# A change to a kernel

A Trainium2 kernel in Tile for eight cores. Each change is traced through the code before it is run; then its result is given, and at the end why.

## The inputs

From the reference program:

~~~python
kernel_name = 'mk_prb_d1_jaxref_r8_150ec5'
~~~

The reference program's inputs, by name, type and shape, before any split over the cores:

~~~text
L0_attn_X: bfloat16 [32, 256, 128]
L0_attn_Wq: bfloat16 [128, 128]
L0_attn_Wk: bfloat16 [128, 128]
L0_attn_Wv: bfloat16 [128, 128]
L0_attn_Wo: bfloat16 [128, 128]
L0_attn_We: bfloat16 [16, 128]
L0_ffn_gate_w: bfloat16 [8, 128]
L0_ffn_w1: bfloat16 [512, 8, 128]
L0_ffn_b1: bfloat16 [8, 512]
L0_ffn_w2: bfloat16 [128, 8, 512]
L0_ffn_b2: bfloat16 [8, 128]
~~~

## The kernel

This version passes the check below.

~~~python
import concourse.bass as bass
import concourse.tile as tile
from concourse import mybir
BF = mybir.dt.bfloat16
F32 = mybir.dt.float32
ALU = mybir.AluOpType
ACT = mybir.ActivationFunctionType
AX = mybir.AxisListType
NB, S, D, H, DK, DE = 4, 256, 128, 16, 8, 16
NT = NB * S // 128
E, F = 8, 512
SCALE = 1.0 / (DK ** 0.5)
def input_shard_spec():
    return {"L0_attn_X": (("core_a", "core_b", "hbm"), None, None)}
def kernel(tc, ins, outs):
    nc = tc.nc
    out = outs[0]
    X = ins["L0_attn_X"]
    with (
        tc.sbuf_pool(name="const", bufs=1) as cp,
        tc.sbuf_pool(name="work", bufs=3) as wp,
        tc.sbuf_pool(name="probs", bufs=4) as pp,
        tc.psum_pool(name="ps_s", bufs=2) as ps_s,
        tc.psum_pool(name="ps_o", bufs=1) as ps_o,
        tc.psum_pool(name="ps_m", bufs=2) as ps_m,
    ):
        x_sb = cp.tile([128, NT, D], BF, name="x_sb")
        Xv = X[:, :, :].rearrange("b (t p) d -> p (b t) d", p=128)
        nc.sync.dma_start(out=x_sb[:, 0:4, :], in_=Xv[:, 0:4, :])
        nc.scalar.dma_start(out=x_sb[:, 4:8, :], in_=Xv[:, 4:8, :])
        wnat = cp.tile([128, 4, D], BF, name="wnat")
        nc.sync.dma_start(out=wnat[:, 0, :], in_=ins["L0_attn_Wq"][:, :])
        nc.scalar.dma_start(out=wnat[:, 1, :], in_=ins["L0_attn_Wk"][:, :])
        wegn = cp.tile([24, D], BF, name="wegn")
        nc.sync.dma_start(out=wegn[0:16, :], in_=ins["L0_attn_We"][:, :])
        nc.sync.dma_start(out=wegn[16:24, :], in_=ins["L0_ffn_gate_w"][:, :])
        nc.scalar.dma_start(out=wnat[:, 2, :], in_=ins["L0_attn_Wv"][:, :])
        nc.sync.dma_start(out=wnat[:, 3, :], in_=ins["L0_attn_Wo"][:, :])
        b1n = cp.tile([E, F], BF, name="b1n")
        nc.sync.dma_start(out=b1n[:], in_=ins["L0_ffn_b1"][:, :])
        b2n = cp.tile([E, D], BF, name="b2n")
        nc.sync.dma_start(out=b2n[:], in_=ins["L0_ffn_b2"][:, :])
        w1n = cp.tile([128, 4, E, D], BF, name="w1n")
        nc.sync.dma_start(out=w1n[:], in_=ins["L0_ffn_w1"][:, :, :].rearrange("(c p) e d -> p c e d", p=128))
        w2n = cp.tile([128, E, F], BF, name="w2n")
        nc.sync.dma_start(out=w2n[:], in_=ins["L0_ffn_w2"][:, :, :])
        ident = cp.tile([128, 128], BF, name="ident")
        nc.gpsimd.memset(ident[:], 1.0)
        nc.gpsimd.affine_select(out=ident[:], in_=ident[:], pattern=[[-1, 128]], compare_op=ALU.is_equal,
                                fill=0.0, base=0, channel_multiplier=1)
        aq = cp.tile([128, H, 32], BF, name="aq")
        ak = cp.tile([128, H, 32], BF, name="ak")
        nc.gpsimd.memset(aq[:], 0.0)
        nc.gpsimd.memset(ak[:], 0.0)
        vaug = cp.tile([128, NT, H, DK + 1], BF, name="vaug")
        nc.gpsimd.memset(vaug[:, :, :, DK:DK + 1], 1.0)
        epsb = cp.tile([128, 1], F32, name="epsb")
        nc.gpsimd.memset(epsb[:], 1e-5)
        iota8 = cp.tile([128, E], F32, name="iota8")
        nc.gpsimd.iota(iota8[:], pattern=[[1, E]], base=0, channel_multiplier=0, allow_small_or_imprecise_dtypes=True)
        st = cp.tile([128, NT, 6], F32, name="st")
        mv = cp.tile([128, NT, 2], F32, name="mv")
        rstd = cp.tile([128, NT], F32, name="rstd")
        xn = cp.tile([128, NT, D], BF, name="xn")
        xnT = cp.tile([128, NT, 128], BF, name="xnT")
        for hf in range(2):
            ts = range(hf * 4, hf * 4 + 4)
            sl = slice(hf * 4, hf * 4 + 4)
            for t in ts:
                nc.vector.bn_stats(out=st[:, t, :], in_=x_sb[:, t, :])
                nc.vector.bn_aggr(out=mv[:, t, :], in_=st[:, t, :])
            nc.scalar.activation(out=rstd[:, sl], in_=mv[:, sl, 1], func=ACT.Sqrt, bias=epsb[:])
            nc.vector.reciprocal(out=rstd[:, sl], in_=rstd[:, sl])
            for t in ts:
                nc.vector.tensor_scalar(out=xn[:, t, :], in0=x_sb[:, t, :], scalar1=mv[:, t, 0:1],
                                        scalar2=rstd[:, t:t + 1], op0=ALU.subtract, op1=ALU.mult)
            tp = ps_m.tile([128, 4, 128], BF, name="tp")
            for i, t in enumerate(ts):
                nc.tensor.transpose(tp[:, i, :], xn[:, t, :], ident[:])
            nc.vector.tensor_copy(out=xnT[:, sl, :], in_=tp[:])
        wvT = cp.tile([128, D], BF, name="wvT")
        woT = cp.tile([128, D], BF, name="woT")
        gT = cp.tile([128, E], BF, name="gT")
        tw = ps_m.tile([128, 5, 128], BF, name="tw", tag="tp")
        nc.tensor.transpose(tw[:, 0, :], wnat[:, 0, :], ident[:])
        nc.tensor.transpose(tw[:, 1, :], wnat[:, 1, :], ident[:])
        nc.tensor.transpose(tw[:, 2, :], wnat[:, 2, :], ident[:])
        nc.tensor.transpose(tw[:, 3, :], wnat[:, 3, :], ident[:])
        nc.tensor.transpose(tw[:, 4, 0:24], wegn[:], ident[0:24, 0:24])
        nc.vector.tensor_copy(out=aq[:, :, 0:DK], in_=tw[:, 0, :].rearrange("p (h r) -> p h r", h=H))
        nc.vector.tensor_copy(out=ak[:, :, 0:DK], in_=tw[:, 1, :].rearrange("p (h r) -> p h r", h=H))
        nc.vector.tensor_scalar(out=aq[:, :, DK:DK + DE], in0=tw[:, 4:5, 0:DE].to_broadcast([128, H, DE]),
                                scalar1=0.1 / SCALE, scalar2=None, op0=ALU.mult)
        nc.vector.tensor_copy(out=ak[:, :, DK:DK + DE], in_=tw[:, 4:5, 0:DE].to_broadcast([128, H, DE]))
        nc.vector.tensor_copy(out=wvT[:], in_=tw[:, 2, :])
        nc.vector.tensor_copy(out=woT[:], in_=tw[:, 3, :])
        nc.vector.tensor_copy(out=gT[:], in_=tw[:, 4, DE:DE + E])
        lg_ps = ps_m.tile([128, NT, E], F32, name="lg_ps", tag="tp")
        for t in range(NT):
            nc.tensor.matmul(lg_ps[:, t, :], lhsT=xnT[:, t, :], rhs=gT[:], start=True, stop=True)
        lg = cp.tile([128, NT, E], F32, name="lg")
        nc.vector.tensor_copy(out=lg[:], in_=lg_ps[:])
        mx = cp.tile([128, NT, 8], F32, name="mx")
        mi = cp.tile([128, NT, 8], mybir.dt.uint32, name="mi")
        for t in range(NT):
            nc.vector.max(out=mx[:, t, :], in_=lg[:, t, :])
            nc.vector.max_index(out=mi[:, t, :], in_max=mx[:, t, :], in_values=lg[:, t, :])
        mif = cp.tile([128, NT, 2], F32, name="mif")
        nc.vector.tensor_copy(out=mif[:], in_=mi[:, :, 0:2])
        ex = cp.tile([128, NT, E], F32, name="ex")
        nc.vector.tensor_tensor(out=ex[:], in0=mx[:], in1=mx[:, :, 0:1].to_broadcast([128, NT, E]), op=ALU.subtract)
        nc.scalar.activation(out=ex[:], in_=ex[:], func=ACT.Exp)
        pr = cp.tile([128, NT, 2], F32, name="pr")
        sm = cp.tile([128, NT], F32, name="sm")
        nc.vector.tensor_reduce(out=sm[:], in_=ex[:], axis=AX.X, op=ALU.add)
        nc.vector.reciprocal(out=sm[:], in_=sm[:])
        nc.vector.tensor_tensor(out=pr[:], in0=ex[:, :, 0:2], in1=sm[:].unsqueeze(2).to_broadcast([128, NT, 2]), op=ALU.mult)
        oh1 = cp.tile([128, NT, E], F32, name="oh1")
        oh2 = cp.tile([128, NT, E], F32, name="oh2")
        io = iota8[:].unsqueeze(1).to_broadcast([128, NT, E])
        nc.vector.tensor_tensor(out=oh1[:], in0=io, in1=mif[:, :, 0:1].to_broadcast([128, NT, E]), op=ALU.is_equal)
        nc.vector.tensor_tensor(out=oh2[:], in0=io, in1=mif[:, :, 1:2].to_broadcast([128, NT, E]), op=ALU.is_equal)
        nc.vector.tensor_tensor(out=oh1[:], in0=oh1[:], in1=pr[:, :, 0:1].to_broadcast([128, NT, E]), op=ALU.mult)
        nc.vector.tensor_tensor(out=oh2[:], in0=oh2[:], in1=pr[:, :, 1:2].to_broadcast([128, NT, E]), op=ALU.mult)
        gate = cp.tile([128, NT, E], F32, name="gate")
        nc.vector.tensor_tensor(out=gate[:], in0=oh1[:], in1=oh2[:], op=ALU.add)
        gateb = cp.tile([128, NT, E], BF, name="gateb")
        nc.vector.tensor_copy(out=gateb[:], in_=gate[:])
        gateT = cp.tile([E, NT, 128], BF, name="gateT")
        gt_ps = ps_m.tile([E, NT, 128], BF, name="gt_ps", tag="tp")
        for t in range(NT):
            nc.tensor.transpose(gt_ps[:, t, :], gateb[:, t, :], ident[:])
        nc.vector.tensor_copy(out=gateT[:], in_=gt_ps[:])
        for hf in range(2):
            vp = ps_m.tile([128, 4, D], F32, name="vp", tag="tp")
            for i in range(4):
                nc.tensor.matmul(vp[:, i, :], lhsT=xnT[:, hf * 4 + i, :], rhs=wvT[:], start=True, stop=True)
            nc.vector.tensor_copy(out=vaug[:, hf * 4:hf * 4 + 4, :, 0:DK],
                                  in_=vp[:].rearrange("p t (h r) -> p t h r", h=H))
        acc = cp.tile([128, NT, D], F32, name="acc")
        qk = cp.tile([128, NB, 4, 2, S], BF, name="qk")
        for b in range(NB):
            av = ps_o.tile([128, 2, H, DK + 1], F32, name="av")
            for g in range(4):
                qp = ps_m.tile([128, 2, S], F32, name="qp", tag="tp")
                rhs = xnT[:, 2 * b:2 * b + 2, :].rearrange("p t q -> p (t q)")
                nc.tensor.matmul(qp[:, 0, :], lhsT=aq[:, 4 * g:4 * g + 4, :].rearrange("p h r -> p (h r)"), rhs=rhs, start=True, stop=True)
                nc.tensor.matmul(qp[:, 1, :], lhsT=ak[:, 4 * g:4 * g + 4, :].rearrange("p h r -> p (h r)"), rhs=rhs, start=True, stop=True)
                nc.vector.tensor_copy(out=qk[:, b, g, :, :], in_=qp[:])
                for jp in range(2):
                    sp = ps_s.tile([128, 2, 2, S], F32, name="sp")
                    for kt in range(2):
                        for jj in range(2):
                            j = jp * 2 + jj
                            nc.tensor.matmul(sp[:, jj, kt, :], lhsT=qk[32 * j:32 * j + 32, b, g, 1, kt * 128:kt * 128 + 128],
                                             rhs=qk[32 * j:32 * j + 32, b, g, 0, :], start=True, stop=True)
                    pt = pp.tile([128, 2, 2, S], BF, name="pt")
                    nc.scalar.activation(out=pt[:], in_=sp[:], func=ACT.Exp, scale=SCALE)
                    for jj in range(2):
                        h = 4 * g + jp * 2 + jj
                        for qt in range(2):
                            for kt in range(2):
                                nc.tensor.matmul(av[:, qt, h, :], lhsT=pt[:, jj, kt, qt * 128:qt * 128 + 128],
                                                 rhs=vaug[:, 2 * b + kt, h, :], start=(kt == 0), stop=(kt == 1))
            rc = wp.tile([128, 2, H], F32, name="rc")
            nc.vector.reciprocal(out=rc[:], in_=av[:, :, :, DK])
            on = wp.tile([128, 2, H, DK], BF, name="on")
            nc.vector.tensor_tensor(out=on[:], in0=av[:, :, :, 0:DK], in1=rc[:].unsqueeze(3).to_broadcast([128, 2, H, DK]), op=ALU.mult)
            ot_ps = ps_m.tile([128, 2, 128], BF, name="ot_ps", tag="tp")
            for qt in range(2):
                nc.tensor.transpose(ot_ps[:, qt, :], on[:, qt, :, :].rearrange("p h r -> p (h r)"), ident[:])
            ot = wp.tile([128, 2, 128], BF, name="ot")
            nc.vector.tensor_copy(out=ot[:], in_=ot_ps[:])
            fin = ps_m.tile([128, 2, D], F32, name="fin", tag="tp")
            for qt in range(2):
                nc.tensor.matmul(fin[:, qt, :], lhsT=ot[:, qt, :], rhs=woT[:], start=True, stop=False)
                nc.tensor.matmul(fin[:, qt, :], lhsT=gateT[:, 2 * b + qt, :], rhs=b2n[:], start=False, stop=True)
            nc.vector.tensor_tensor(out=acc[:, 2 * b:2 * b + 2, :], in0=fin[:], in1=x_sb[:, 2 * b:2 * b + 2, :], op=ALU.add)
        b1T = cp.tile([128, 4, E], F32, name="b1T")
        b1p = ps_m.tile([128, 4, E], BF, name="b1p", tag="tp")
        for c in range(4):
            nc.tensor.transpose(b1p[:, c, :], b1n[:, c * 128:c * 128 + 128], ident[0:E, 0:E])
        nc.vector.tensor_copy(out=b1T[:], in_=b1p[:])
        w1T = cp.tile([128, E, F], BF, name="w1T")
        w2T = cp.tile([128, E, 4, D], BF, name="w2T")
        for e in range(E):
            t1 = ps_m.tile([128, 2, 4, 128], BF, name="t1", tag="tp")
            for c in range(4):
                nc.tensor.transpose(t1[:, 0, c, :], w1n[:, c, e, :], ident[:])
                nc.tensor.transpose(t1[:, 1, c, :], w2n[:, e, c * 128:c * 128 + 128], ident[:])
            nc.vector.tensor_copy(out=w1T[:, e, :], in_=t1[:, 0, :, :].rearrange("p c f -> p (c f)"))
            nc.vector.tensor_copy(out=w2T[:, e, :, :], in_=t1[:, 1, :, :])
        for e in range(E):
            hT = wp.tile([128, 4, NT, 128], BF, name="hT", bufs=2)
            for c in range(4):
                hp = ps_s.tile([128, NT, 128], F32, name="hp", tag="sp")
                for hf in range(2):
                    nc.tensor.matmul(hp[:, hf * 4:hf * 4 + 4, :].rearrange("p t q -> p (t q)"), lhsT=w1T[:, e, c * 128:c * 128 + 128],
                                     rhs=xnT[:, hf * 4:hf * 4 + 4, :].rearrange("p t q -> p (t q)"), start=True, stop=True)
                nc.scalar.activation(out=hT[:, c, :, :], in_=hp[:], func=ACT.Gelu_apprx_tanh, bias=b1T[:, c, e:e + 1])
            for t in range(NT):
                yp = ps_m.tile([128, D], F32, name="yp", tag="tp")
                for c in range(4):
                    nc.tensor.matmul(yp[:], lhsT=hT[:, c, t, :], rhs=w2T[:, e, c, :], start=(c == 0), stop=(c == 3))
                nc.vector.scalar_tensor_tensor(out=acc[:, t, :], in0=yp[:], scalar=gate[:, t, e:e + 1], in1=acc[:, t, :],
                                               op0=ALU.mult, op1=ALU.add)
        ob = cp.tile([128, NT, D], BF, name="ob")
        nc.vector.tensor_copy(out=ob[:], in_=acc[:])
        every = cp.tile([128, 8, NT * D], BF, name="every")
        with tc.collective(replica_groups=[list(range(8))], shared_outs=[every[:]], sems=1) as cc:
            (recv,) = cc.sems
            cc.remote_dma_broadcast_einops(every[:], ob[:].rearrange("p t d -> p (t d)"), remote_sem=recv, repeat="R p f -> S p R f")
            cc.wait_inc(recv, 16, acquire=[every[:]])
        for r in range(8):
            eng = nc.sync if r % 2 == 0 else nc.scalar
            eng.dma_start(out=out[4 * r:4 * r + 4, :, :].rearrange("b (t p) d -> p (b t) d", p=128),
                          in_=every[:, r, :].rearrange("p (t d) -> p t d", d=D))
~~~

## The check

Each version is built for the chip and then run in the instruction-level simulator with its race detector on. The run must end, and the outputs must be finite and agree with the reference within bounds. A version can fail by a data race, a semaphore race, a deadlock, NaN or inf, wrong values, a read of memory that it has not written, or a refusal by the build. The simulator fills memory that was never written with NaN and refuses most reads of bytes that still belong to an earlier tile. Tile gives a tile its slot at its first write; tiles of one tag take their slots in the order in which the code first writes them, while other ready work may be reordered; a deadlock over slots is found when the kernel is built. The race detector takes semaphore waits and drains, with what follows from them, as order. Queue order serves between TensorE's matmuls and transposes, except in the row-tile case below; on another engine it does not order a compute instruction's write after an earlier compute instruction's read, whatever the distance. It also counts as data races, when nothing orders them, two engines on one PSUM bank and 32-partition quadrant, reads included; two matmuls from different row tiles of one tiling mode into one bank and quadrant; and two Pool instructions in which different Q7 cores both read or both write the same 16 partitions, the cores being counted from each operand's start partition. A wait on an engine's compute instruction covers its earlier compute instructions. Most reads of SBUF or PSUM bytes last written under another tensor's name are refused, padding included.

## Change 1, to the kernel above

~~~diff
--- before.py
+++ after.py
@@ -1,152 +1,144 @@
 import concourse.bass as bass
 import concourse.tile as tile
 from concourse import mybir
+from concourse.libnrt import ArmIdentity
+from concourse.kernels.custom_comms.operand import get_peer_info
 BF = mybir.dt.bfloat16
 F32 = mybir.dt.float32
+I32 = mybir.dt.int32
+U32 = mybir.dt.uint32
 ALU = mybir.AluOpType
 ACT = mybir.ActivationFunctionType
 AX = mybir.AxisListType
+ENG = mybir.EngineType
 NB, S, D, H, DK, DE = 4, 256, 128, 16, 8, 16
 NT = NB * S // 128
 E, F = 8, 512
 SCALE = 1.0 / (DK ** 0.5)
+HT = NT // 2
+BLK = 32
+NSC = 10
+NBK = NSC * 128 // BLK
+EW = 2 * F
 def input_shard_spec():
-    return {"L0_attn_X": (("core_a", "core_b", "hbm"), None, None)}
+    ax = ("core_a", "core_b", "hbm")
+    return {"L0_attn_X": (ax, None, None), "L0_ffn_w1": (None, ax, None),
+            "L0_ffn_w2": (None, ax, None), "L0_ffn_b1": (ax, None)}
 def kernel(tc, ins, outs):
     nc = tc.nc
     out = outs[0]
     X = ins["L0_attn_X"]
+    phys = {ArmIdentity(i, n=128).logical: ArmIdentity(i, n=128).pa for i in range(128)}
     with (
         tc.sbuf_pool(name="const", bufs=1) as cp,
         tc.sbuf_pool(name="work", bufs=3) as wp,
-        tc.sbuf_pool(name="probs", bufs=4) as pp,
+        tc.sbuf_pool(name="probs", bufs=5) as pp,
+        tc.tile_pool(name="dram", bufs=1, space=bass.MemoryType.DRAM) as dp,
         tc.psum_pool(name="ps_s", bufs=2) as ps_s,
         tc.psum_pool(name="ps_o", bufs=1) as ps_o,
-        tc.psum_pool(name="ps_m", bufs=2) as ps_m,
+        tc.psum_pool(name="ps_m", bufs=3) as ps_m,
     ):
-        x_sb = cp.tile([128, NT, D], BF, name="x_sb")
-        Xv = X[:, :, :].rearrange("b (t p) d -> p (b t) d", p=128)
-        nc.sync.dma_start(out=x_sb[:, 0:4, :], in_=Xv[:, 0:4, :])
-        nc.scalar.dma_start(out=x_sb[:, 4:8, :], in_=Xv[:, 4:8, :])
-        wnat = cp.tile([128, 4, D], BF, name="wnat")
-        nc.sync.dma_start(out=wnat[:, 0, :], in_=ins["L0_attn_Wq"][:, :])
-        nc.scalar.dma_start(out=wnat[:, 1, :], in_=ins["L0_attn_Wk"][:, :])
-        wegn = cp.tile([24, D], BF, name="wegn")
-        nc.sync.dma_start(out=wegn[0:16, :], in_=ins["L0_attn_We"][:, :])
-        nc.sync.dma_start(out=wegn[16:24, :], in_=ins["L0_ffn_gate_w"][:, :])
-        nc.scalar.dma_start(out=wnat[:, 2, :], in_=ins["L0_attn_Wv"][:, :])
-        nc.sync.dma_start(out=wnat[:, 3, :], in_=ins["L0_attn_Wo"][:, :])
-        b1n = cp.tile([E, F], BF, name="b1n")
-        nc.sync.dma_start(out=b1n[:], in_=ins["L0_ffn_b1"][:, :])
-        b2n = cp.tile([E, D], BF, name="b2n")
-        nc.sync.dma_start(out=b2n[:], in_=ins["L0_ffn_b2"][:, :])
-        w1n = cp.tile([128, 4, E, D], BF, name="w1n")
-        nc.sync.dma_start(out=w1n[:], in_=ins["L0_ffn_w1"][:, :, :].rearrange("(c p) e d -> p c e d", p=128))
-        w2n = cp.tile([128, E, F], BF, name="w2n")
-        nc.sync.dma_start(out=w2n[:], in_=ins["L0_ffn_w2"][:, :, :])
-        ident = cp.tile([128, 128], BF, name="ident")
-        nc.gpsimd.memset(ident[:], 1.0)
-        nc.gpsimd.affine_select(out=ident[:], in_=ident[:], pattern=[[-1, 128]], compare_op=ALU.is_equal,
-                                fill=0.0, base=0, channel_multiplier=1)
-        aq = cp.tile([128, H, 32], BF, name="aq")
-        ak = cp.tile([128, H, 32], BF, name="ak")
-        nc.gpsimd.memset(aq[:], 0.0)
-        nc.gpsimd.memset(ak[:], 0.0)
-        vaug = cp.tile([128, NT, H, DK + 1], BF, name="vaug")
-        nc.gpsimd.memset(vaug[:, :, :, DK:DK + 1], 1.0)
-        epsb = cp.tile([128, 1], F32, name="epsb")
-        nc.gpsimd.memset(epsb[:], 1e-5)
-        iota8 = cp.tile([128, E], F32, name="iota8")
-        nc.gpsimd.iota(iota8[:], pattern=[[1, E]], base=0, channel_multiplier=0, allow_small_or_imprecise_dtypes=True)
-        st = cp.tile([128, NT, 6], F32, name="st")
-        mv = cp.tile([128, NT, 2], F32, name="mv")
-        rstd = cp.tile([128, NT], F32, name="rstd")
-        xn = cp.tile([128, NT, D], BF, name="xn")
-        xnT = cp.tile([128, NT, 128], BF, name="xnT")
-        for hf in range(2):
-            ts = range(hf * 4, hf * 4 + 4)
-            sl = slice(hf * 4, hf * 4 + 4)
-            for t in ts:
-                nc.vector.bn_stats(out=st[:, t, :], in_=x_sb[:, t, :])
-                nc.vector.bn_aggr(out=mv[:, t, :], in_=st[:, t, :])
-            nc.scalar.activation(out=rstd[:, sl], in_=mv[:, sl, 1], func=ACT.Sqrt, bias=epsb[:])
-            nc.vector.reciprocal(out=rstd[:, sl], in_=rstd[:, sl])
-            for t in ts:
-                nc.vector.tensor_scalar(out=xn[:, t, :], in0=x_sb[:, t, :], scalar1=mv[:, t, 0:1],
-                                        scalar2=rstd[:, t:t + 1], op0=ALU.subtract, op1=ALU.mult)
-            tp = ps_m.tile([128, 4, 128], BF, name="tp")
-            for i, t in enumerate(ts):
-                nc.tensor.transpose(tp[:, i, :], xn[:, t, :], ident[:])
-            nc.vector.tensor_copy(out=xnT[:, sl, :], in_=tp[:])
-        wvT = cp.tile([128, D], BF, name="wvT")
-        woT = cp.tile([128, D], BF, name="woT")
-        gT = cp.tile([128, E], BF, name="gT")
-        tw = ps_m.tile([128, 5, 128], BF, name="tw", tag="tp")
-        nc.tensor.transpose(tw[:, 0, :], wnat[:, 0, :], ident[:])
-        nc.tensor.transpose(tw[:, 1, :], wnat[:, 1, :], ident[:])
-        nc.tensor.transpose(tw[:, 2, :], wnat[:, 2, :], ident[:])
-        nc.tensor.transpose(tw[:, 3, :], wnat[:, 3, :], ident[:])
-        nc.tensor.transpose(tw[:, 4, 0:24], wegn[:], ident[0:24, 0:24])
-        nc.vector.tensor_copy(out=aq[:, :, 0:DK], in_=tw[:, 0, :].rearrange("p (h r) -> p h r", h=H))
-        nc.vector.tensor_copy(out=ak[:, :, 0:DK], in_=tw[:, 1, :].rearrange("p (h r) -> p h r", h=H))
-        nc.vector.tensor_scalar(out=aq[:, :, DK:DK + DE], in0=tw[:, 4:5, 0:DE].to_broadcast([128, H, DE]),
-                                scalar1=0.1 / SCALE, scalar2=None, op0=ALU.mult)
-        nc.vector.tensor_copy(out=ak[:, :, DK:DK + DE], in_=tw[:, 4:5, 0:DE].to_broadcast([128, H, DE]))
-        nc.vector.tensor_copy(out=wvT[:], in_=tw[:, 2, :])
-        nc.vector.tensor_copy(out=woT[:], in_=tw[:, 3, :])
-        nc.vector.tensor_copy(out=gT[:], in_=tw[:, 4, DE:DE + E])
-        lg_ps = ps_m.tile([128, NT, E], F32, name="lg_ps", tag="tp")
-        for t in range(NT):
-            nc.tensor.matmul(lg_ps[:, t, :], lhsT=xnT[:, t, :], rhs=gT[:], start=True, stop=True)
-        lg = cp.tile([128, NT, E], F32, name="lg")
-        nc.vector.tensor_copy(out=lg[:], in_=lg_ps[:])
-        mx = cp.tile([128, NT, 8], F32, name="mx")
-        mi = cp.tile([128, NT, 8], mybir.dt.uint32, name="mi")
-        for t in range(NT):
-            nc.vector.max(out=mx[:, t, :], in_=lg[:, t, :])
-            nc.vector.max_index(out=mi[:, t, :], in_max=mx[:, t, :], in_values=lg[:, t, :])
-        mif = cp.tile([128, NT, 2], F32, name="mif")
-        nc.vector.tensor_copy(out=mif[:], in_=mi[:, :, 0:2])
-        ex = cp.tile([128, NT, E], F32, name="ex")
-        nc.vector.tensor_tensor(out=ex[:], in0=mx[:], in1=mx[:, :, 0:1].to_broadcast([128, NT, E]), op=ALU.subtract)
-        nc.scalar.activation(out=ex[:], in_=ex[:], func=ACT.Exp)
-        pr = cp.tile([128, NT, 2], F32, name="pr")
-        sm = cp.tile([128, NT], F32, name="sm")
-        nc.vector.tensor_reduce(out=sm[:], in_=ex[:], axis=AX.X, op=ALU.add)
-        nc.vector.reciprocal(out=sm[:], in_=sm[:])
-        nc.vector.tensor_tensor(out=pr[:], in0=ex[:, :, 0:2], in1=sm[:].unsqueeze(2).to_broadcast([128, NT, 2]), op=ALU.mult)
-        oh1 = cp.tile([128, NT, E], F32, name="oh1")
-        oh2 = cp.tile([128, NT, E], F32, name="oh2")
-        io = iota8[:].unsqueeze(1).to_broadcast([128, NT, E])
-        nc.vector.tensor_tensor(out=oh1[:], in0=io, in1=mif[:, :, 0:1].to_broadcast([128, NT, E]), op=ALU.is_equal)
-        nc.vector.tensor_tensor(out=oh2[:], in0=io, in1=mif[:, :, 1:2].to_broadcast([128, NT, E]), op=ALU.is_equal)
-        nc.vector.tensor_tensor(out=oh1[:], in0=oh1[:], in1=pr[:, :, 0:1].to_broadcast([128, NT, E]), op=ALU.mult)
-        nc.vector.tensor_tensor(out=oh2[:], in0=oh2[:], in1=pr[:, :, 1:2].to_broadcast([128, NT, E]), op=ALU.mult)
-        gate = cp.tile([128, NT, E], F32, name="gate")
-        nc.vector.tensor_tensor(out=gate[:], in0=oh1[:], in1=oh2[:], op=ALU.add)
-        gateb = cp.tile([128, NT, E], BF, name="gateb")
-        nc.vector.tensor_copy(out=gateb[:], in_=gate[:])
-        gateT = cp.tile([E, NT, 128], BF, name="gateT")
-        gt_ps = ps_m.tile([E, NT, 128], BF, name="gt_ps", tag="tp")
-        for t in range(NT):
-            nc.tensor.transpose(gt_ps[:, t, :], gateb[:, t, :], ident[:])
-        nc.vector.tensor_copy(out=gateT[:], in_=gt_ps[:])
-        for hf in range(2):
-            vp = ps_m.tile([128, 4, D], F32, name="vp", tag="tp")
-            for i in range(4):
-                nc.tensor.matmul(vp[:, i, :], lhsT=xnT[:, hf * 4 + i, :], rhs=wvT[:], start=True, stop=True)
-            nc.vector.tensor_copy(out=vaug[:, hf * 4:hf * 4 + 4, :, 0:DK],
-                                  in_=vp[:].rearrange("p t (h r) -> p t h r", h=H))
-        acc = cp.tile([128, NT, D], F32, name="acc")
-        qk = cp.tile([128, NB, 4, 2, S], BF, name="qk")
-        for b in range(NB):
-            av = ps_o.tile([128, 2, H, DK + 1], F32, name="av")
-            for g in range(4):
+        wall = cp.tile([128, E, EW], BF, name="wall")
+        every = cp.tile([128, 8, NB, 2 * D], BF, name="every")
+        wallf = wall[:].rearrange("p e f -> p (e f)")
+        with (
+            tc.collective(replica_groups=[list(range(8))], shared_outs=[wall[:], every[:]], sems=3) as cc,
+        ):
+          with tc.manual_schedule(engines={ENG.Activation}):
+            x_sb = cp.tile([128, NT, D], BF, name="x_sb")
+            Xv = X[:, :, :].rearrange("b (p t) d -> p b (t d)", t=2)
+            xb = x_sb[:].rearrange("p (b t) d -> p b (t d)", t=2)
+            nc.sync.dma_start(out=xb[:, 0:2, :], in_=Xv[:, 0:2, :])
+            nc.scalar.dma_start(out=xb[:, 2:4, :], in_=Xv[:, 2:4, :])
+            wnat = cp.tile([128, 4, D], BF, name="wnat")
+            wegn = cp.tile([24, D], BF, name="wegn")
+            nc.sync.dma_start(out=wnat[:, 0, :], in_=ins["L0_attn_Wq"][:, :])
+            nc.scalar.dma_start(out=wnat[:, 1, :], in_=ins["L0_attn_Wk"][:, :])
+            nc.sync.dma_start(out=wegn[0:16, :], in_=ins["L0_attn_We"][:, :])
+            nc.scalar.dma_start(out=wegn[16:24, :], in_=ins["L0_ffn_gate_w"][:, :])
+            w1n = cp.tile([128, 4, D], BF, name="w1n")
+            nc.sync.dma_start(out=w1n[:], in_=ins["L0_ffn_w1"][:, :, :].rearrange("(c p) e d -> p (c e) d", p=128))
+            w2n = cp.tile([128, F], BF, name="w2n")
+            nc.scalar.dma_start(out=w2n[:], in_=ins["L0_ffn_w2"][:, :, :].rearrange("d e f -> d (e f)"))
+            mine = cp.tile([128, EW], BF, name="mine")
+            nc.sync.dma_start(out=mine[127:128, 0:F], in_=ins["L0_ffn_b1"][:, :])
+            nc.sync.dma_start(out=wnat[:, 2, :], in_=ins["L0_attn_Wv"][:, :])
+            nc.sync.dma_start(out=wnat[:, 3, :], in_=ins["L0_attn_Wo"][:, :])
+            b2n = cp.tile([E, D], BF, name="b2n")
+            nc.sync.dma_start(out=b2n[:], in_=ins["L0_ffn_b2"][:, :])
+            epsb = cp.tile([128, 1], F32, name="epsb")
+            nc.vector.memset(epsb[:], 1e-5)
+            ident = cp.tile([128, 128], BF, name="ident")
+            nc.gpsimd.memset(ident[:], 1.0)
+            nc.gpsimd.affine_select(out=ident[:], in_=ident[:], pattern=[[-1, 128]], compare_op=ALU.is_equal,
+                                    fill=0.0, base=0, channel_multiplier=1)
+            aq = cp.tile([128, H, 32], BF, name="aq")
+            ak = cp.tile([128, H, 32], BF, name="ak")
+            nc.vector.memset(aq[:], 0.0)
+            nc.vector.memset(ak[:], 0.0)
+            vaug = cp.tile([128, NT, H, DK + 1], BF, name="vaug")
+            nc.gpsimd.memset(vaug[:, :, :, DK:DK + 1], 1.0)
+            iota8 = cp.tile([128, E], F32, name="iota8")
+            nc.gpsimd.iota(iota8[:], pattern=[[1, E]], base=0, channel_multiplier=0, allow_small_or_imprecise_dtypes=True)
+            iob = cp.tile([128, NBK], F32, name="iob")
+            nc.gpsimd.iota(iob[:], pattern=[[BLK, NBK]], base=0, channel_multiplier=0, allow_small_or_imprecise_dtypes=True)
+            ones = cp.tile([128, 128], BF, name="ones")
+            nc.gpsimd.memset(ones[:], 1.0)
+            su = cp.tile([128, 128], BF, name="su")
+            nc.gpsimd.affine_select(out=su[:], in_=ones[:], pattern=[[1, 128]], compare_op=ALU.is_gt,
+                                    fill=0.0, base=0, channel_multiplier=-1)
+            tri = cp.tile([128, E, E], F32, name="tri")
+            nc.gpsimd.memset(tri[:], float(BLK))
+            nc.gpsimd.affine_select(out=tri[:], in_=tri[:], pattern=[[1, E], [-1, E]], compare_op=ALU.is_gt,
+                                    fill=0.0, base=0, channel_multiplier=0)
+            zt = cp.tile([128, NSC * D], BF, name="zt")
+            nc.gpsimd.memset(zt[:], 0.0)
+            Xs = [dp.tile([128 * NSC, D], BF, name=f"Xs{h}") for h in range(2)]
+            Ys = [dp.tile([128 * NSC, D], BF, name=f"Ys{h}") for h in range(2)]
+            for h in range(2):
+                nc.gpsimd.dma_start(out=Xs[h][:, :].rearrange("(p s) d -> p (s d)", p=128), in_=zt[:])
+            st = cp.tile([128, NT, 6], F32, name="st")
+            mv = cp.tile([128, NT, 2], F32, name="mv")
+            rstd = cp.tile([128, NT], F32, name="rstd")
+            xn = cp.tile([128, NT, D], BF, name="xn")
+            xnT = cp.tile([128, NT, 128], BF, name="xnT")
+            for hf in range(2):
+                ts = range(hf * 4, hf * 4 + 4)
+                sl = slice(hf * 4, hf * 4 + 4)
+                for t in ts:
+                    nc.vector.bn_stats(out=st[:, t, :], in_=x_sb[:, t, :])
+                    nc.vector.bn_aggr(out=mv[:, t, :], in_=st[:, t, :])
+                nc.scalar.activation(out=rstd[:, sl], in_=mv[:, sl, 1], func=ACT.Sqrt, bias=epsb[:])
+                nc.vector.reciprocal(out=rstd[:, sl], in_=rstd[:, sl])
+                for t in ts:
+                    nc.vector.tensor_scalar(out=xn[:, t, :], in0=x_sb[:, t, :], scalar1=mv[:, t, 0:1],
+                                            scalar2=rstd[:, t:t + 1], op0=ALU.subtract, op1=ALU.mult)
+                tp = ps_m.tile([128, 4, 128], BF, name="tp")
+                for i, t in enumerate(ts):
+                    nc.tensor.transpose(tp[:, i, :], xn[:, t, :], ident[:])
+                nc.vector.tensor_copy(out=xnT[:, sl, :], in_=tp[:])
+            wvT = cp.tile([128, D], BF, name="wvT")
+            woT = cp.tile([128, D], BF, name="woT")
+            gT = cp.tile([128, E], BF, name="gT")
+            tw = ps_m.tile([128, 5, 128], BF, name="tw", tag="tp")
+            nc.tensor.transpose(tw[:, 0, :], wnat[:, 0, :], ident[:])
+            nc.tensor.transpose(tw[:, 1, :], wnat[:, 1, :], ident[:])
+            nc.tensor.transpose(tw[:, 4, 0:24], wegn[:], ident[0:24, 0:24])
+            nc.vector.tensor_copy(out=gT[:], in_=tw[:, 4, DE:DE + E])
+            nc.vector.tensor_copy(out=aq[:, :, 0:DK], in_=tw[:, 0, :].rearrange("p (h r) -> p h r", h=H))
+            nc.vector.tensor_copy(out=ak[:, :, 0:DK], in_=tw[:, 1, :].rearrange("p (h r) -> p h r", h=H))
+            nc.vector.tensor_scalar(out=aq[:, :, DK:DK + DE], in0=tw[:, 4:5, 0:DE].to_broadcast([128, H, DE]),
+                                    scalar1=0.1 / SCALE, scalar2=None, op0=ALU.mult)
+            nc.vector.tensor_copy(out=ak[:, :, DK:DK + DE], in_=tw[:, 4:5, 0:DE].to_broadcast([128, H, DE]))
+            qk = cp.tile([128, NB, 4, 2, S], BF, name="qk")
+            def emit_qk(b, g):
                 qp = ps_m.tile([128, 2, S], F32, name="qp", tag="tp")
                 rhs = xnT[:, 2 * b:2 * b + 2, :].rearrange("p t q -> p (t q)")
                 nc.tensor.matmul(qp[:, 0, :], lhsT=aq[:, 4 * g:4 * g + 4, :].rearrange("p h r -> p (h r)"), rhs=rhs, start=True, stop=True)
                 nc.tensor.matmul(qp[:, 1, :], lhsT=ak[:, 4 * g:4 * g + 4, :].rearrange("p h r -> p (h r)"), rhs=rhs, start=True, stop=True)
                 nc.vector.tensor_copy(out=qk[:, b, g, :, :], in_=qp[:])
+            def emit_s(b, g):
+                pts = []
                 for jp in range(2):
                     sp = ps_s.tile([128, 2, 2, S], F32, name="sp")
                     for kt in range(2):
@@ -156,62 +148,230 @@
                                              rhs=qk[32 * j:32 * j + 32, b, g, 0, :], start=True, stop=True)
                     pt = pp.tile([128, 2, 2, S], BF, name="pt")
                     nc.scalar.activation(out=pt[:], in_=sp[:], func=ACT.Exp, scale=SCALE)
+                    pts.append(pt)
+                return pts
+            avs = {}
+            def emit_av(b, g, pts):
+                if g == 0:
+                    avs[b] = ps_o.tile([128, 2, H, DK + 1], F32, name="av")
+                av = avs[b]
+                for jp in range(2):
                     for jj in range(2):
                         h = 4 * g + jp * 2 + jj
                         for qt in range(2):
                             for kt in range(2):
-                                nc.tensor.matmul(av[:, qt, h, :], lhsT=pt[:, jj, kt, qt * 128:qt * 128 + 128],
+                                nc.tensor.matmul(av[:, qt, h, :], lhsT=pts[jp][:, jj, kt, qt * 128:qt * 128 + 128],
                                                  rhs=vaug[:, 2 * b + kt, h, :], start=(kt == 0), stop=(kt == 1))
-            rc = wp.tile([128, 2, H], F32, name="rc")
-            nc.vector.reciprocal(out=rc[:], in_=av[:, :, :, DK])
-            on = wp.tile([128, 2, H, DK], BF, name="on")
-            nc.vector.tensor_tensor(out=on[:], in0=av[:, :, :, 0:DK], in1=rc[:].unsqueeze(3).to_broadcast([128, 2, H, DK]), op=ALU.mult)
-            ot_ps = ps_m.tile([128, 2, 128], BF, name="ot_ps", tag="tp")
-            for qt in range(2):
-                nc.tensor.transpose(ot_ps[:, qt, :], on[:, qt, :, :].rearrange("p h r -> p (h r)"), ident[:])
-            ot = wp.tile([128, 2, 128], BF, name="ot")
-            nc.vector.tensor_copy(out=ot[:], in_=ot_ps[:])
-            fin = ps_m.tile([128, 2, D], F32, name="fin", tag="tp")
-            for qt in range(2):
-                nc.tensor.matmul(fin[:, qt, :], lhsT=ot[:, qt, :], rhs=woT[:], start=True, stop=False)
-                nc.tensor.matmul(fin[:, qt, :], lhsT=gateT[:, 2 * b + qt, :], rhs=b2n[:], start=False, stop=True)
-            nc.vector.tensor_tensor(out=acc[:, 2 * b:2 * b + 2, :], in0=fin[:], in1=x_sb[:, 2 * b:2 * b + 2, :], op=ALU.add)
-        b1T = cp.tile([128, 4, E], F32, name="b1T")
-        b1p = ps_m.tile([128, 4, E], BF, name="b1p", tag="tp")
-        for c in range(4):
-            nc.tensor.transpose(b1p[:, c, :], b1n[:, c * 128:c * 128 + 128], ident[0:E, 0:E])
-        nc.vector.tensor_copy(out=b1T[:], in_=b1p[:])
-        w1T = cp.tile([128, E, F], BF, name="w1T")
-        w2T = cp.tile([128, E, 4, D], BF, name="w2T")
-        for e in range(E):
-            t1 = ps_m.tile([128, 2, 4, 128], BF, name="t1", tag="tp")
+            acc = cp.tile([128, NT, D], F32, name="acc")
+            rc = cp.tile([128, NB, 2, H], F32, name="rc")
+            def emit_fin(b):
+                av = avs[b]
+                nc.vector.reciprocal(out=rc[:, b, :, :], in_=av[:, :, :, DK])
+                on = wp.tile([128, 2, H, DK], BF, name="on")
+                nc.vector.tensor_tensor(out=on[:], in0=av[:, :, :, 0:DK], in1=rc[:, b, :, :].unsqueeze(3).to_broadcast([128, 2, H, DK]), op=ALU.mult)
+                ot_ps = ps_m.tile([128, 2, 128], BF, name="ot_ps", tag="tp")
+                for qt in range(2):
+                    nc.tensor.transpose(ot_ps[:, qt, :], on[:, qt, :, :].rearrange("p h r -> p (h r)"), ident[:])
+                ot = wp.tile([128, 2, 128], BF, name="ot")
+                nc.vector.tensor_copy(out=ot[:], in_=ot_ps[:])
+                fin = ps_m.tile([128, 2, D], F32, name="fin", tag="tp")
+                for qt in range(2):
+                    nc.tensor.matmul(fin[:, qt, :], lhsT=ot[:, qt, :], rhs=woT[:], start=True, stop=False)
+                    nc.tensor.matmul(fin[:, qt, :], lhsT=gateT[:, 2 * b + qt, :], rhs=b2n[:], start=False, stop=True)
+                nc.vector.tensor_tensor(out=acc[:, 2 * b:2 * b + 2, :], in0=fin[:], in1=x_sb[:, 2 * b:2 * b + 2, :], op=ALU.add)
+            emit_qk(0, 0)
+            lg_ps = ps_m.tile([128, NT, E], F32, name="lg_ps", tag="tp")
+            for t in range(NT):
+                nc.tensor.matmul(lg_ps[:, t, :], lhsT=xnT[:, t, :], rhs=gT[:], start=True, stop=True)
+            lg = cp.tile([128, NT, E], F32, name="lg")
+            nc.vector.tensor_copy(out=lg[:], in_=lg_ps[:])
+            mx = cp.tile([128, NT, 8], F32, name="mx")
+            mi = cp.tile([128, NT, 8], U32, name="mi")
+            for t in range(NT):
+                nc.vector.max(out=mx[:, t, :], in_=lg[:, t, :])
+                nc.vector.max_index(out=mi[:, t, :], in_max=mx[:, t, :], in_values=lg[:, t, :])
+            mif = cp.tile([128, 2, NT], F32, name="mif")
+            nc.vector.tensor_copy(out=mif[:].rearrange("p k t -> p t k"), in_=mi[:, :, 0:2])
+            oh = cp.tile([128, 2, NT, E], BF, name="oh")
+            nc.vector.tensor_tensor(out=oh[:].rearrange("p k t e -> p (k t) e"),
+                                    in0=iota8[:].unsqueeze(1).to_broadcast([128, 2 * NT, E]),
+                                    in1=mif[:].rearrange("p k t -> p (k t)").unsqueeze(2).to_broadcast([128, 2 * NT, E]), op=ALU.is_equal)
+            ms = cp.tile([128, 2, HT, E], BF, name="ms")
+            nc.vector.tensor_tensor(out=ms[:].rearrange("p h t e -> p (h t) e"), in0=oh[:, 0, :, :], in1=oh[:, 1, :, :], op=ALU.add)
+            pf = ps_m.tile([128, 2, HT + 1, E], F32, name="pf", tag="tp")
+            nc.tensor.matmul(pf[:, :, 0:HT, :], lhsT=su[:], rhs=ms[:], start=True, stop=False)
+            for tt in range(HT - 1):
+                n = HT - 1 - tt
+                nc.tensor.matmul(pf[:, :, tt + 1:HT, :], lhsT=ones[:], rhs=ms[:, :, tt:tt + 1, :].to_broadcast([128, 2, n, E]),
+                                 start=False, stop=(tt == HT - 2))
+            for tt in range(HT):
+                nc.tensor.matmul(pf[:, :, HT, :], lhsT=ones[:], rhs=ms[:, :, tt, :], start=(tt == 0), stop=(tt == HT - 1))
+            cmp = cp.tile([128, 2, E, 16], F32, name="cmp")
+            for h in range(2):
+                nc.vector.tensor_tensor(out=cmp[:, h, :, :], in0=pf[:, h, HT, :].unsqueeze(2).to_broadcast([128, E, 16]),
+                                        in1=iob[:, 0:16].unsqueeze(1).to_broadcast([128, E, 16]), op=ALU.is_gt)
+            nblk = cp.tile([128, 2, E], F32, name="nblk")
+            nc.vector.tensor_reduce(out=nblk[:], in_=cmp[:], axis=AX.X, op=ALU.add)
+            trm = cp.tile([128, 2, E, E], F32, name="trm")
+            for h in range(2):
+                nc.vector.tensor_tensor(out=trm[:, h, :, :], in0=tri[:], in1=nblk[:, h, :].unsqueeze(1).to_broadcast([128, E, E]), op=ALU.mult)
+            b32 = cp.tile([128, 2, E], F32, name="b32")
+            nc.vector.tensor_reduce(out=b32[:], in_=trm[:], axis=AX.X, op=ALU.add)
+            q = cp.tile([128, 2, HT, E], F32, name="q")
+            nc.vector.tensor_tensor(out=q[:], in0=pf[:, :, 0:HT, :], in1=b32[:].unsqueeze(2).to_broadcast([128, 2, HT, E]), op=ALU.add)
+            qm = cp.tile([128, 2, NT, E], F32, name="qm")
+            for k in range(2):
+                nc.vector.tensor_tensor(out=qm[:, k, :, :], in0=oh[:, k, :, :], in1=q[:].rearrange("p h t e -> p (h t) e"), op=ALU.mult)
+            posi = cp.tile([128, 2, NT], I32, name="posi")
+            with nc.allow_low_precision("slot numbers are small integers, exact in every format used"):
+                nc.vector.tensor_reduce(out=posi[:], in_=qm[:], axis=AX.X, op=ALU.add)
+            lo = cp.tile([128, 2, NT], I32, name="lo")
+            nc.vector.tensor_scalar(out=lo[:], in0=posi[:], scalar1=127, scalar2=None, op0=ALU.bitwise_and)
+            hi = cp.tile([128, 2, NT], I32, name="hi")
+            nc.vector.tensor_scalar(out=hi[:], in0=posi[:], scalar1=7, scalar2=None, op0=ALU.logical_shift_right)
+            idx = cp.tile([128, 2, NT], U32, name="idx")
+            nc.vector.scalar_tensor_tensor(out=idx[:], in0=lo[:], scalar=float(NSC), in1=hi[:], op0=ALU.mult, op1=ALU.add)
+            nc.vector.memset(xn[:, :, D - 1:D], 1.0)
+            xs = [cp.tile([128, NSC, D], BF, name=f"xs{h}") for h in range(2)]
+            for h in range(2):
+                scs = []
+                for t in range(h * HT, h * HT + HT):
+                    for k in range(2):
+                        i = nc.gpsimd.indirect_dma_start(out=Xs[h][:, :], out_offset=bass.IndirectOffsetOnAxis(ap=idx[:, k, t:t + 1], axis=0),
+                                                         in_=xn[:, t, :], in_offset=None)
+                        for p in scs:
+                            tc.declare_no_dep(i.ins, p.ins, reason="slots of different assignments are different rows")
+                        scs.append(i)
+                nc.sync.dma_start(out=xs[h][:].rearrange("p s d -> p (s d)"), in_=Xs[h][:, :].rearrange("(p s) d -> p (s d)", p=128))
+            ebc = cp.tile([1, 2, NBK, E - 1], F32, name="ebc")
+            for h in range(2):
+                nc.vector.tensor_tensor(out=ebc[:, h, :, :], in0=b32[0:1, h, 1:E].unsqueeze(1).to_broadcast([1, NBK, E - 1]),
+                                        in1=iob[0:1, :].unsqueeze(2).to_broadcast([1, NBK, E - 1]), op=ALU.is_le)
+            ebf = cp.tile([1, 2, NBK], F32, name="ebf")
+            nc.vector.tensor_reduce(out=ebf[:], in_=ebc[:], axis=AX.X, op=ALU.add)
+            eb = cp.tile([1, 2, NBK], I32, name="eb")
+            nc.vector.tensor_scalar(out=eb[:], in0=ebf[:], scalar1=float(EW), scalar2=None, op0=ALU.mult)
+            w1d = cp.tile([128, 4, D], BF, name="w1d")
+            nc.gpsimd.tensor_tensor(out=w1d[:], in0=w1n[:], in1=w1n[:, :, D - 1:D].to_broadcast([128, 4, D]), op=ALU.subtract)
+            t1 = ps_m.tile([128, EW], BF, name="t1", tag="tp")
             for c in range(4):
-                nc.tensor.transpose(t1[:, 0, c, :], w1n[:, c, e, :], ident[:])
-                nc.tensor.transpose(t1[:, 1, c, :], w2n[:, e, c * 128:c * 128 + 128], ident[:])
-            nc.vector.tensor_copy(out=w1T[:, e, :], in_=t1[:, 0, :, :].rearrange("p c f -> p (c f)"))
-            nc.vector.tensor_copy(out=w2T[:, e, :, :], in_=t1[:, 1, :, :])
-        for e in range(E):
-            hT = wp.tile([128, 4, NT, 128], BF, name="hT", bufs=2)
+                nc.tensor.transpose(t1[:, c * 128:c * 128 + 128], w1d[:, c, :], ident[:])
             for c in range(4):
-                hp = ps_s.tile([128, NT, 128], F32, name="hp", tag="sp")
-                for hf in range(2):
-                    nc.tensor.matmul(hp[:, hf * 4:hf * 4 + 4, :].rearrange("p t q -> p (t q)"), lhsT=w1T[:, e, c * 128:c * 128 + 128],
-                                     rhs=xnT[:, hf * 4:hf * 4 + 4, :].rearrange("p t q -> p (t q)"), start=True, stop=True)
-                nc.scalar.activation(out=hT[:, c, :, :], in_=hp[:], func=ACT.Gelu_apprx_tanh, bias=b1T[:, c, e:e + 1])
+                nc.tensor.transpose(t1[:, F + c * 128:F + c * 128 + 128], w2n[:, c * 128:c * 128 + 128], ident[:])
+            nc.scalar.copy(out=mine[0:127, 0:F], in_=t1[0:127, 0:F])
+            nc.scalar.copy(out=mine[:, F:EW], in_=t1[:, F:EW])
+            cc.remote_dma_broadcast_einops(wall[:], mine[:], remote_sem=cc.sems[0], repeat="R p f -> S p R f")
+            cc.wait_inc(cc.sems[0], 16, acquire=[wall[:]])
+            pend = []
+            def pair(n):
+                b, g = divmod(n, 4)
+                if n + 1 < 16:
+                    emit_qk(*divmod(n + 1, 4))
+                pend.append((b, g, emit_s(b, g)))
+                if len(pend) > 1:
+                    pb, pg, pts = pend.pop(0)
+                    emit_av(pb, pg, pts)
+                    if pg == 3:
+                        emit_fin(pb)
+            def emit_v(hf):
+                vp = ps_m.tile([128, 4, D], F32, name="vp", tag="tp")
+                for i in range(4):
+                    nc.tensor.matmul(vp[:, i, :], lhsT=xnT[:, hf * 4 + i, :], rhs=wvT[:], start=True, stop=True)
+                nc.vector.tensor_copy(out=vaug[:, hf * 4:hf * 4 + 4, :, 0:DK],
+                                      in_=vp[:].rearrange("p t (h r) -> p t h r", h=H))
+            pair(0)
+            tw2 = ps_m.tile([128, 2, 128], BF, name="tw2", tag="tp")
+            nc.tensor.transpose(tw2[:, 0, :], wnat[:, 2, :], ident[:])
+            nc.tensor.transpose(tw2[:, 1, :], wnat[:, 3, :], ident[:])
+            nc.vector.tensor_copy(out=wvT[:], in_=tw2[:, 0, :])
+            nc.vector.tensor_copy(out=woT[:], in_=tw2[:, 1, :])
+            emit_v(0)
+            ex = cp.tile([128, NT, E], F32, name="ex")
+            nc.vector.tensor_tensor(out=ex[:], in0=mx[:], in1=mx[:, :, 0:1].to_broadcast([128, NT, E]), op=ALU.subtract)
+            nc.scalar.activation(out=ex[:], in_=ex[:], func=ACT.Exp)
+            pair(1)
+            emit_v(1)
+            pr = cp.tile([128, 2, NT], F32, name="pr")
+            sm = cp.tile([128, NT], F32, name="sm")
+            nc.vector.tensor_reduce(out=sm[:], in_=ex[:], axis=AX.X, op=ALU.add)
+            nc.vector.reciprocal(out=sm[:], in_=sm[:])
+            nc.vector.tensor_tensor(out=pr[:], in0=ex[:, :, 0:2].rearrange("p t k -> p k t"),
+                                    in1=sm[:].unsqueeze(1).to_broadcast([128, 2, NT]), op=ALU.mult)
+            gm = cp.tile([128, 2, NT, E], F32, name="gm")
+            nc.vector.tensor_tensor(out=gm[:].rearrange("p k t e -> p (k t) e"), in0=oh[:].rearrange("p k t e -> p (k t) e"),
+                                    in1=pr[:].rearrange("p k t -> p (k t)").unsqueeze(2).to_broadcast([128, 2 * NT, E]), op=ALU.mult)
+            gateb = cp.tile([128, NT, E], BF, name="gateb")
+            nc.vector.tensor_tensor(out=gateb[:], in0=gm[:, 0, :, :], in1=gm[:, 1, :, :], op=ALU.add)
+            gateT = cp.tile([E, NT, 128], BF, name="gateT")
+            gt_ps = ps_m.tile([E, NT, 128], BF, name="gt_ps", tag="tp")
             for t in range(NT):
-                yp = ps_m.tile([128, D], F32, name="yp", tag="tp")
-                for c in range(4):
-                    nc.tensor.matmul(yp[:], lhsT=hT[:, c, t, :], rhs=w2T[:, e, c, :], start=(c == 0), stop=(c == 3))
-                nc.vector.scalar_tensor_tensor(out=acc[:, t, :], in0=yp[:], scalar=gate[:, t, e:e + 1], in1=acc[:, t, :],
+                nc.tensor.transpose(gt_ps[:, t, :], gateb[:, t, :], ident[:])
+            nc.vector.tensor_copy(out=gateT[:], in_=gt_ps[:])
+            for n in range(2, 12):
+                pair(n)
+            xeT = [cp.tile([128, NSC, 128], BF, name=f"xeT{h}") for h in range(2)]
+            ys = [cp.tile([128, NSC, D], BF, name=f"ys{h}") for h in range(2)]
+            G = cp.tile([128, 2, NT, D], BF, name="G")
+            for h in range(2):
+                for s0 in range(0, NSC, 5):
+                    xp = ps_m.tile([128, 5, 128], BF, name="xp", tag="tp")
+                    for i in range(5):
+                        nc.tensor.transpose(xp[:, i, :], xs[h][:, s0 + i, :], ident[:])
+                    nc.vector.tensor_copy(out=xeT[h][:, s0:s0 + 5, :], in_=xp[:])
+                xf = xeT[h][:].rearrange("p s q -> p (s q)")
+                for gq in range(NBK // 8):
+                    _, regs = nc.values_load_multi_w_load_instructions(
+                        eb[0:1, h, gq * 8:gq * 8 + 8], engines=[ENG.PE], min_val=0, max_val=(E - 1) * EW,
+                        skip_runtime_bounds_check_because="a count of at most seven compares times the stride")
+                    hp = ps_s.tile([128, 4, 256], F32, name="hp", tag="sp")
+                    for bi in range(8):
+                        rhs = xf[:, gq * 256 + bi * BLK:gq * 256 + bi * BLK + BLK]
+                        for c in range(4):
+                            nc.tensor.matmul(hp[:, c, bi * BLK:bi * BLK + BLK], lhsT=wallf[:, bass.ds(regs[bi] + c * 128, 128)],
+                                             rhs=rhs, start=True, stop=True)
+                    hT = wp.tile([128, 4, 256], BF, name="hT")
+                    nc.scalar.activation(out=hT[:], in_=hp[:], func=ACT.Gelu_apprx_tanh)
+                    yp = ps_m.tile([128, 256], F32, name="yp", tag="tp")
+                    for bi in range(8):
+                        for c in range(4):
+                            nc.tensor.matmul(yp[:, bi * BLK:bi * BLK + BLK], lhsT=wallf[:, bass.ds(regs[bi] + (F + c * 128), 128)],
+                                             rhs=hT[:, c, bi * BLK:bi * BLK + BLK], start=(c == 0), stop=(c == 3))
+                    yT = wp.tile([128, 256], BF, name="yT")
+                    nc.vector.tensor_copy(out=yT[:], in_=yp[:])
+                    yt = ps_m.tile([128, 2, 128], BF, name="yt", tag="tp")
+                    for i in range(2):
+                        nc.tensor.transpose(yt[:, i, :], yT[:, i * 128:i * 128 + 128], ident[:])
+                    nc.vector.tensor_copy(out=ys[h][:, gq * 2:gq * 2 + 2, :], in_=yt[:])
+                nc.sync.dma_start(out=Ys[h][:, :].rearrange("(p s) d -> p (s d)", p=128), in_=ys[h][:].rearrange("p s d -> p (s d)"))
+                for t in range(h * HT, h * HT + HT):
+                    for k in range(2):
+                        nc.gpsimd.indirect_dma_start(out=G[:, k, t, :], out_offset=None, in_=Ys[h][:, :],
+                                                     in_offset=bass.IndirectOffsetOnAxis(ap=idx[:, k, t:t + 1], axis=0))
+            for n in range(12, 16):
+                pair(n)
+            pb, pg, pts = pend.pop(0)
+            emit_av(pb, pg, pts)
+            emit_fin(pb)
+          ob = cp.tile([128, NB, 2 * D], BF, name="ob")
+          ov = out[:, :, :].rearrange("(r b) (p t) d -> p r b (t d)", r=8, t=2)
+          for h in range(2):
+            for t in range(h * HT, h * HT + HT):
+                nc.vector.scalar_tensor_tensor(out=acc[:, t, :], in0=G[:, 0, t, :], scalar=pr[:, 0, t:t + 1], in1=acc[:, t, :],
                                                op0=ALU.mult, op1=ALU.add)
-        ob = cp.tile([128, NT, D], BF, name="ob")
-        nc.vector.tensor_copy(out=ob[:], in_=acc[:])
-        every = cp.tile([128, 8, NT * D], BF, name="every")
-        with tc.collective(replica_groups=[list(range(8))], shared_outs=[every[:]], sems=1) as cc:
-            (recv,) = cc.sems
-            cc.remote_dma_broadcast_einops(every[:], ob[:].rearrange("p t d -> p (t d)"), remote_sem=recv, repeat="R p f -> S p R f")
-            cc.wait_inc(recv, 16, acquire=[every[:]])
-        for r in range(8):
-            eng = nc.sync if r % 2 == 0 else nc.scalar
-            eng.dma_start(out=out[4 * r:4 * r + 4, :, :].rearrange("b (t p) d -> p (b t) d", p=128),
-                          in_=every[:, r, :].rearrange("p (t d) -> p t d", d=D))
+                nc.vector.scalar_tensor_tensor(out=ob[:, t // 2, (t % 2) * D:(t % 2) * D + D], in0=G[:, 1, t, :],
+                                               scalar=pr[:, 1, t:t + 1], in1=acc[:, t, :], op0=ALU.mult, op1=ALU.add)
+            bs = slice(2 * h, 2 * h + 2)
+            for arm in tc.SwitchCoreId([ENG.Pool, ENG.SP], n=128):
+                rank = arm.logical % 8
+                if rank:
+                    peer = get_peer_info(arm.pa, phys[arm.logical - rank])
+                    cc.remote_dma(every[:, rank, bs, :], ob[:, bs, :], remote_sem=cc.sems[1 + h], pid=peer.peer_pid,
+                                  routing_id=peer.peer_routing_id, dma_engine_mask=peer.peer_dma_mask)
+                else:
+                    n = 0
+                    for r in range(1, 8):
+                        n += bin(get_peer_info(phys[arm.logical + r], arm.pa).peer_dma_mask).count("1")
+                    cc.wait_inc(cc.sems[1 + h], n, acquire=[every[:, 1:8, bs, :]])
+                    for b in range(2 * h, 2 * h + 2):
+                        nc.sync.dma_start(out=ov[:, 1:8, b, :], in_=every[:, 1:8, b, :])
+            nc.scalar.dma_start(out=ov[:, 0, bs, :], in_=ob[:, bs, :])
~~~

### Trace

1. Hunks in order.
- Header: new constants, `HT=4`, `NSC=10`, `NBK=40`, `EW=1024`. Expert weights are now sharded one expert per core.
- Pools: `probs` 5, `ps_m` 3, and a DRAM pool.
- Setup: one collective with 3 semaphores holds `wall` and `every`. X is loaded as "(p t)". The Activation order is manual.
- Routing: new `pf`, `cmp`, `trm`, `q`, `idx`; scatters into `Xs`, loads into `xs`.
- Weights: `w1d`, `t1`, `mine`, broadcast to `wall`.
- Attention becomes a one-deep pipeline over `pair(n)`.
- The FFN runs on 32-slot blocks with register-selected weights, then `Ys` and gathers into `G`.
- Output goes by `remote_dma` to rank 0.

2. PSUM space. `sp` and `hp` are 4 KiB, so two bufs take 4 banks. `av` is 2·16·9·4 = 1152 B, one bank. The `tp` tag has three bufs; its largest tiles are `t1` (1024·2 = 2048 B), `qp` (2048 B), `vp` (2048 B) and `gt_ps` (2048 B), so 3 banks. The total is exactly 8. For SBUF the large items are `wall` 16 KiB, `every` 16 KiB, `qk` 16 KiB, `pt` 10 KiB, `hT` 6 KiB and `xs`, `xeT`, `ys` 5 KiB each; the sum is far below 208 KiB.

3. Token order. `"b (p t) d -> p b (t d)"` puts token 2p+t at partition p, tile 2b+t. Attention sums over all keys and has no position term, so a permuted key order is harmless. `ov` uses the same "(p t)", and `ob[:, t // 2, (t % 2) * D...]` matches. Closed.

4. Does the second start in `pf` destroy the first group? `su[p,j]` is 1 for j>p, giving an exclusive count. Accumulation: tt=0 adds to tiles 1..3, tt=1 to 2..3, tt=2 to 3 with stop. Only then does `pf[:, :, HT, :]` start. By the Trainium skill's PSUM page a start clears bits, not data, and the first group is already complete. All K=128, one row tile. Values are small integers, exact.

5. Do slots fit? `cmp` compares the count with 0,32,..,480, so `nblk` is ceil(count/32), at most 16 for 512 tokens. The total is 1024 assignments plus padding. At most 39 blocks are needed, below 40. `tri` keeps 32 where e>e', so `b32` is the exclusive offset. Slot 1247 gives lo=95, hi=9, row 959, inside 1280 rows. Distinct assignments have distinct rows.

6. Does the row formula match the read back? `idx = lo*10 + hi`, and `Xs` is read as "(p s) d", so slot p+128s lands at `xs[p, s]`. Transposing tile s gives column s·128+p, the slot number. `ys` is stored by the same formula and gathered with the same `idx`. For experts, `ebc` counts offsets at or below 32·i: the first block gives the first occupied expert, trailing blocks give 7, and times 1024 the register is at most 7168. The top slice is 7168+512+384+128 = 8192, the edge of `wallf`. In bounds.

7. Unwritten or reused data in `Xs`? `zt` fills all rows before the scatters, so padding slots read zero and give finite outputs. The scatters drop order only among themselves with `declare_no_dep`; rows differ, so no bytes collide. The `xs` load still reads after all eight. How the builder prunes the older writers after a dropped edge is not visible; nothing printed removes the load's own edges.

8. The bias trick. `xn[:, :, D-1:D]` becomes 1.0 after the `xnT` transposes, which Tile orders as write after read. A normalised row sums to about zero, so subtracting w's last column lets that feature go. `w1d` column 127 is zero, and row 127 of `mine[:, 0:F]` holds b1 by DMA while in those columns ACT writes only `mine[0:127, 0:F]`. The bf16 residue is small against the weights. Each block then yields w·x + b1, so Gelu needs no bias. `w1d` on Pool reads SBUF only and is legal. In `"p (c e) d"`, e has size 1, so the merged axis is just c.

9. Attention slots. Before pair n, `pend` holds one pair of `pt`; `emit_s` adds two, so four live tiles fit in 5. `av` of the next b is first written in `emit_av(b,0)`, which follows `emit_fin(b-1)`. `vaug` tiles 0-3 come from `emit_v(0)` before `pair(1)` emits the first `emit_av`, and tiles 4-7 from `emit_v(1)` before pair 9. `gateT` exists before `emit_fin(0)` in pair 4. Each `sp` half is one bank per jj, so different row tiles write different banks; slot reuse passes through the ACT read.

10. Can manual Activation order close a cycle? The ACT sequence is Sqrt twice, `t1` copies, then Exps, ex, Exps through pair 11, ten Gelus, Exps of pairs 12-15. Each needs only inputs written before it in code order. `pt` of pair 11 stays held through the FFN, but pair 12 needs two more of five. `hp` uses the two `sp` slots, freed by each Gelu. No cycle.

11. FFN accumulation. In `hp` each write is a single complete group; in `yp`, block bi finishes four matmuls before bi+1 starts and clears bits. Transposes fill even, contiguous runs. Matmuls reading `wallf` by register follow the acquire of `wall`.

12. Semaphores. The broadcast uses sems[0] with 16 as in the passing code. Each half h has its own sems[1+h], so increments of one half cannot satisfy the other's wait. The wait count n sums the mask bits of the seven senders, the same `peer_dma_mask` function that senders pass. One increment per participating engine is consistent with how DMA engines count; the remote form is not printed.

13. Outputs. Final sums use `pr[:, k]` with `G[:, k]`, and b2 came through `gateT`. Only rank 0 writes 1:8 of `out`; other ranks write only slot 0, with their own rows. Whether other cores' `out` is compared is not shown; if it were, unwritten bytes would show. The explicit rank switch reads as a gather to the core that holds the result. `ov[:, 0]` and `ov[:, 1:8]` are disjoint, and the two halves of `ob` and `every` are disjoint too.

14. Weighing: no printed line yields a certain fault. The riskiest new access is the dropped order of the scatters, closed by distinct `idx` rows and the `xs` load that follows them. Remaining doubts are the rank-0-only output and the unseen remote increment count. The forecast is a pass.

Verdict before the run: it passes the check (chance of passing: 70 in 100).

### Result

The version passed the check.

## Why change 1 passed

A near version read memory that it had not written, or went out of bounds:

~~~text
concourse.bass_interp.WorkerFailure: Worker process crashed during simulation: 2 (exit code 1), 3 (exit code 1), 4 (exit code 1), 5 (exit code 1), 6 (exit code 1), 7 (exit code 1), 8 (exit code 1)
Worker 2 raised RuntimeError: Attempt to read data for sbuf tensor every_115 (id: 7) accessed memory that's uninitialized
(The other workers' errors are in this exception's `raised`, and on stderr.)
~~~

From that version to this one:

~~~diff
--- before.py
+++ after.py
@@ -362,5 +362,5 @@
                                                scalar=pr[:, 1, t:t + 1], in1=acc[:, t, :], op0=ALU.mult, op1=ALU.add)
             bs = slice(2 * h, 2 * h + 2)
-            for arm in tc.SwitchCoreId([ENG.Pool], n=128):
+            for arm in tc.SwitchCoreId([ENG.Pool, ENG.SP], n=128):
                 rank = arm.logical % 8
                 if rank:
@@ -373,6 +373,5 @@
                         n += bin(get_peer_info(phys[arm.logical + r], arm.pa).peer_dma_mask).count("1")
                     cc.wait_inc(cc.sems[1 + h], n, acquire=[every[:, 1:8, bs, :]])
-            nc.sync.dma_start(out=ov[:, 0, bs, :], in_=ob[:, bs, :])
-            for b in range(2 * h, 2 * h + 2):
-                eng = nc.sync if b % 2 else nc.scalar
-                eng.dma_start(out=ov[:, 1:8, b, :], in_=every[:, 1:8, b, :])
+                    for b in range(2 * h, 2 * h + 2):
+                        nc.sync.dma_start(out=ov[:, 1:8, b, :], in_=every[:, 1:8, b, :])
+            nc.scalar.dma_start(out=ov[:, 0, bs, :], in_=ob[:, bs, :])
~~~

The place that could most easily have broken is the gather to rank 0. `cc.remote_dma(every[:, rank, bs, :], ob[:, bs, :], ...)` runs only under `if rank:` and targets the rank-0 core, so on ranks 1 to 7 nothing printed ever writes `every`. The rule, from the check: a version can fail by a read of memory that it has not written.

In this version `nc.sync.dma_start(out=ov[:, 1:8, b, :], in_=every[:, 1:8, b, :])` stands inside the `else` arm, which only rank 0 executes, with `ENG.SP` added to the switch for that queue. `cc.wait_inc` executes nothing itself; the read waits for n because its buffer lies in `acquire=[every[:, 1:8, bs, :]]`. Slot 0 of `every` stays unwritten on rank 0 too, but the slice 1:8 skips it and `ov[:, 0, bs, :]` comes from `ob`.

The near version issued the same reads after the switch, on every core. Its message names `every_115` as uninitialized on worker 2 and lists workers 2 to 8: seven, likely ranks 1 to 7, while worker 1, likely rank 0, is absent. Waiting could not have helped there, since no data was coming to those cores.

On a chip. No chip run of this version is shown, and a pass in the simulator leaves that open.

The trace in hindsight. Step 13 came nearest: "Only rank 0 writes 1:8 of `out`; other ranks write only slot 0". It treated this as a question of which output is compared and did not say that `every` is unwritten on ranks 1 to 7, so that the arm is what prevents a refused read. Step 14 therefore named the scatters as the riskiest access. Step 7 left the dropped scatter order to the unseen builder, step 12 the remote increment count and step 13 the comparison of other cores' `out`; the pass settles all three for the check.

To carry over. When a broadcast is replaced by a gather to one rank, check that each read of the receive buffer stands in the arm of the rank that receives, unless the other cores write those bytes themselves; without that, those bytes are never written there.
